# A change to a kernel

A Trainium2 kernel in raw Bass. Each change is traced through the code before it is run; then its result is given, and at the end why.

## The inputs

From the reference program:

~~~python
kernel_name = 'mk_conv_preact_d1_conv_nchw64_r2_b7154a'
_drawn_inputs = setup_inputs
def setup_inputs(seed: int=0):
    np.random.seed(seed)
    _w = jnp.asarray
    def _rec_inputs():
        import jax
        import jax.numpy as jnp
        _gk = jax.random.key(seed)
        x = -7.109e-05 + 0.9999 * jax.random.normal(jax.random.fold_in(_gk, 1), (16, 32, 128, 128), jnp.float32)
        return x
    x = _rec_inputs()
    def _L0_conv_setup():
        import jax, jax.numpy as jnp
        from jax import lax
        import numpy as np
        B, C, H, W = (16, 32, 128, 128)
        K = 3
        PAD = (K - 1) // 2
        key = jax.random.key(seed)
        ks = jax.random.split(key, 5)
        x = jax.random.normal(ks[0], (B, C, H, W), dtype=jnp.float32)
        w1 = jax.random.normal(ks[1], (C * K * K, C), dtype=jnp.float32) * 0.1
        b1 = jax.random.normal(ks[2], (C * K * K,), dtype=jnp.float32) * 0.1
        fscale = jax.random.normal(ks[3], (C,), dtype=jnp.float32) * 0.1
        conv_bias = jax.random.normal(ks[4], (C,), dtype=jnp.float32) * 0.1
        return {'x': x, 'w1': w1, 'b1': b1, 'fscale': fscale, 'conv_bias': conv_bias}
    _L0_conv_all = _L0_conv_setup()
    _L0_conv_in = {k: v for k, v in _L0_conv_all.items() if k in ('w1', 'b1', 'fscale', 'conv_bias')}
    del _L0_conv_all
    return {'x': x, 'L0_conv_w1': _L0_conv_in['w1'], 'L0_conv_b1': _L0_conv_in['b1'], 'L0_conv_fscale': _L0_conv_in['fscale'], 'L0_conv_conv_bias': _L0_conv_in['conv_bias']}
def setup_inputs(seed=0):
    import zlib
    import numpy as np
    out = dict(_drawn_inputs(seed))
    spreads = {}
    factors = {}
    for name, (base, spread) in spreads.items():
        noise = np.random.default_rng([zlib.crc32(name.encode()), seed]).standard_normal(out[name].shape)
        drawn = base * np.exp(spread * noise) if base else spread * noise
        out[name] = jnp.asarray(drawn.astype(out[name].dtype))
    for name, factor in factors.items():
        out[name] = (out[name] * factor).astype(out[name].dtype)
    return out
~~~

## The kernel

This version passes the check below. Parts that the changes do not touch are left out, as marked.

~~~python
from contextlib import ExitStack
import numpy as np
import concourse.bass as bass
from concourse import mybir
F32 = mybir.dt.float32
ALU = mybir.AluOpType
ACT = mybir.ActivationFunctionType
AX_X = mybir.AxisListType.X
B, C, H, W = 16, 32, 128, 128
TAPS = 3
PARITIES, ROWS, SLOTS = 2, 16, 4
HALF = ROWS * SLOTS
PARTS = PARITIES * HALF
GROUPS = C // SLOTS
STEP = ROWS - 2
BLOCKS = (H - 2) // STEP
COLS = W // PARITIES
STRIDE = COLS + 2
SPAN = BLOCKS * COLS
PAIRED = 7
HALVED = BLOCKS - PAIRED
BANK = 512
BANKS = 2
START = BANK - PAIRED * COLS
END = BANK + HALVED * COLS
LAID = BLOCKS * STRIDE
CONV_TILES = 3
WARM = 240
START_AHEAD, AHEAD = 4, 6
PIECES = ((0, 1), (1, BLOCKS))
IMAGE = H * W
EPS = 1e-5
TINY = 1e-18
SETS = TAPS * TAPS
MATRICES = GROUPS * TAPS
TRIPLES = HALF // TAPS
XBUFS, OBUFS = 5, 2
LOADS = 2
STORES = 2
FIRST_LOADS = 4
PAIR = 2
PAIRS = GROUPS // PAIR
INPUTS = TAPS * C + TAPS
_AT = {}
_N = 0
for _name, _width in (("average", PARTS), ("band", TAPS * HALF), ("turn", TAPS),
# ... lines 47 to 49 left out
CONST_COLS = _N
def place():
    p = np.arange(PARTS)
    return p // HALF, p % HALF // SLOTS, p % SLOTS
def phases():
    _, row, slot = place()
    return (row + slot) % TAPS
# ... lines 57 to 77 left out
    spread = np.zeros((PARTS, INPUTS), np.float32)
# ... lines 79 to 106 left out
        rows = v[:, :, :, STEP * k:STEP * k + ROWS]
        laid[:, :, :, :, :, k, 1:1 + COLS] = rows.transpose(0, 5, 3, 1, 2, 4)
    for k in range(PAIRED, BLOCKS):
        rows = w[:, :, :, STEP * k:STEP * k + ROWS].transpose(0, 3, 1, 2, 4)
# ... lines 111 to 118 left out
        first = 0 if k == 0 else 1
        last = ROWS if k == BLOCKS - 1 else ROWS - 1
        rows = slice(STEP * k + first, STEP * k + last)
# ... lines 122 to 127 left out
def build(nc, x, w1r, gate, const, out):
    with ExitStack() as ctx:
        def sb(name, shape, dt=F32):
            return ctx.enter_context(nc.sbuf_tensor(name, shape, dt))
        def ps(name, shape):
            return ctx.enter_context(nc.psum_tensor(name, shape, F32))
        def sem(name):
            return ctx.enter_context(nc.semaphore(name))
        cst = sb("cst", [PARTS, CONST_COLS])
# ... lines 137 to 149 left out
        def const_of(name):
            a, b = _AT[name]
            return cst[:, a:b]
        xs = sb("xs", [PARTS, XBUFS, GROUPS, BLOCKS, STRIDE])
# ... lines 154 to 156 left out
        pieces = sb("pieces", [PARTS, 2, GROUPS, len(PIECES), 6])
        row_stats = sb("row_stats", [PARTS, 2, GROUPS, 2])
        shift = sb("shift", [PARTS, 2, 2, GROUPS])
        moments = sb("moments", [PARTS, 2, GROUPS])
        square = sb("square", [PARTS, GROUPS])
        dev_mean = sb("dev_mean", [PARTS, GROUPS])
# ... lines 163 to 165 left out
        inv_std = sb("inv_std", [PARTS, 2, GROUPS])
# ... lines 167 to 170 left out
        def neg_mean_of(j):
            return shift[:, j % 2, 1]
        avg = sb("avg", [PARTS, GROUPS])
        avg_cols = sb("avg_cols", [PARTS, INPUTS])
# ... lines 175 to 177 left out
        conv_ps = ps("conv_ps", [128, CONV_TILES, BANKS * BANK])
# ... lines 179 to 185 left out
        first_loaded = [sem(f"first_loaded{k}") for k in range(FIRST_LOADS)]
# ... lines 187 to 190 left out
        consts_loaded = sem("consts_loaded")
        ones_set = sem("ones_set")
# ... lines 193 to 197 left out
        inv_ready = sem("inv_ready")
        last_columns_set = sem("last_columns_set")
        pieces_done = sem("pieces_done")
        counted_ready = sem("counted_ready")
        rows_done = sem("rows_done")
        mean_half = sem("mean_half")
        mean_done = sem("mean_done")
        neg_mean_ready = sem("neg_mean_ready")
        dev_ready = sem("dev_ready")
        square_ready = sem("square_ready")
        moments_ready = sem("moments_ready")
        zstats_half = sem("zstats_half")
        zstats_done = sem("zstats_done")
        zstats_copied = sem("zstats_copied")
        r_ready = sem("r_ready")
        g1_ready = sem("g1_ready")
# ... lines 214 to 222 left out
        avg_ready = sem("avg_ready")
        avg_cols_ready = sem("avg_cols_ready")
# ... lines 225 to 228 left out
        sig_ready = sem("sig_ready")
        tap_ready = sem("tap_ready")
# ... lines 231 to 241 left out
        def at_least(eng, s, value):
            if value > 0:
                eng.wait_ge(s, value)
# ... lines 245 to 253 left out
        def _(sp):
            def load(i):
                per = GROUPS // LOADS
                for h in range(LOADS):
                    if i >= XBUFS:
                        sp.wait_ge(product_ready, GROUPS * (i - XBUFS) + per * (h + 1))
                        sp.wait_ge(linear_ready, GROUPS * (i - XBUFS) + per * (h + 1))
                    sp.dma_start(xs[:, i % XBUFS, per * h:per * (h + 1)].rearrange("p g k w -> p (g k w)"),
                                 x[i][:, per * h * LAID:per * (h + 1) * LAID]).then_inc(x_loaded[i % XBUFS][h], 16)
            def load_first():
                per = GROUPS // FIRST_LOADS
                for k in range(FIRST_LOADS):
                    sp.dma_start(xs[:, 0, per * k:per * (k + 1)].rearrange("p g k w -> p (g k w)"),
                                 x[0][:, per * k * LAID:per * (k + 1) * LAID]).then_inc(first_loaded[k], 16)
            def store(i, first, count):
                sp.dma_start(out[i][:, first * SPAN:(first + count) * SPAN],
                             outs[:, i % OBUFS, first:first + count].rearrange("p g n -> p (g n)")
                             ).then_inc(outs_free[i % OBUFS], 16)
            load_first()
            sp.dma_start(gates[:].rearrange("p a g -> p (a g)"), gate).then_inc(gates_loaded, 16)
            sp.dma_start(cst[:], const).then_inc(consts_loaded, 16)
            sp.dma_start(w1s[:].rearrange("p s t -> p (s t)"), w1r).then_inc(weights_loaded, 16)
            for i in range(1, XBUFS):
                load(i)
            for i in range(B - 1):
                per = PAIRS // STORES
                for h in range(STORES):
                    sp.wait_ge(out_ready, PAIRS * i + per * (h + 1))
                    store(i, h * per * PAIR, per * PAIR)
                if i + XBUFS < B:
                    load(i + XBUFS)
            for k in range(PAIRS - 1):
                sp.wait_ge(out_ready, PAIRS * (B - 1) + k + 1)
                store(B - 1, k * PAIR, PAIR)
            for k in range(PAIR):
                sp.wait_ge(last_ready, k + 1)
                store(B - 1, (PAIRS - 1) * PAIR + k, 1)
            sp.wait_ge(outs_free[0], 16 * STORES * (B // 2))
            sp.wait_ge(outs_free[1], 16 * STORES * (B // 2 - 1) + 16 * (PAIRS - 1 + PAIR))
        @block.tensor
        def _(pe):
            pe.wait_ge(consts_loaded, 16)
            TOP, BOTTOM = slice(0, HALF), slice(HALF, PARTS)
            def average(rows, cols):
                return const_of("average")[rows, cols]
            def mean_even(j):
                pe.wait_ge(rows_done, j + 1)
                for cols in (TOP, BOTTOM):
                    nc.tensor.matmul(stat_ps[cols, 0:GROUPS], average(TOP, cols), row_stats[TOP, j % 2, :, 0],
                                     start=True, stop=False).then_inc(mean_half, 1)
            def mean_odd(j):
                pe.wait_ge(mean_half, 2 * (j - 1))
                for cols in (TOP, BOTTOM):
                    nc.tensor.matmul(stat_ps[cols, 0:GROUPS], average(BOTTOM, cols), row_stats[BOTTOM, j % 2, :, 0],
                                     start=False, stop=True).then_inc(mean_done, 1)
            def spread_even(j):
                pe.wait_ge(moments_ready, j + 1)
                for cols in (TOP, BOTTOM):
                    nc.tensor.matmul(stat_ps[cols, GROUPS:3 * GROUPS], average(TOP, cols),
                                     moments[TOP].rearrange("p a g -> p (a g)"),
                                     start=True, stop=False).then_inc(zstats_half, 1)
            def spread_odd(j):
                pe.wait_ge(zstats_half, 2 * j)
                for cols in (TOP, BOTTOM):
                    nc.tensor.matmul(stat_ps[cols, GROUPS:3 * GROUPS], average(BOTTOM, cols),
                                     moments[BOTTOM].rearrange("p a g -> p (a g)"),
                                     start=False, stop=True).then_inc(zstats_done, 1)
            def mean_whole(j):
                pe.wait_ge(rows_done, j + 1)
                nc.tensor.matmul(mean_ps, const_of("average"), row_stats[:, j % 2, :, 0],
                                 start=True, stop=True).then_inc(mean_done, 1)
            def spread_whole(j):
                pe.wait_ge(moments_ready, j + 1)
                nc.tensor.matmul(zstats_ps, const_of("average"), moments[:].rearrange("p a g -> p (a g)"),
                                 start=True, stop=True).then_inc(zstats_done, 1)
            def rows_of(rows, s, cols):
                return avg_rows[rows, s * PARTS + cols.start:s * PARTS + cols.stop]
            def averages_whole(j):
                pe.wait_ge(avg_cols_ready, j + 1)
                nc.tensor.matmul(avg_ps, avg_cols[TOP], const_of("phase")[TOP],
                                 start=True, stop=True).then_inc(avg_rows_done, 1)
            def dynamics_whole(j):
                pe.wait_ge(constants_set, 1)
                pe.wait_ge(weights_turned, TAPS)
                pe.wait_ge(avg_rows_ready, j + 1)
                for s in range(SLOTS):
                    ins = nc.tensor.matmul(sums_ps, rows_of(slice(0, INPUTS), s, slice(0, PARTS)), w1s[0:INPUTS, s],
                                           start=s == 0, stop=s == SLOTS - 1)
                ins.then_inc(dyn_done, 1)
            def averages(j):
                pe.wait_ge(avg_cols_ready, j + 1)
                for outs_of in (slice(0, HALF), slice(HALF, INPUTS)):
                    nc.tensor.matmul(stat_ps[outs_of, 128:128 + PARTS], avg_cols[TOP, outs_of], const_of("phase")[TOP],
                                     start=True, stop=True).then_inc(avg_rows_done, 1)
            def dynamics_first(j):
                at_least(pe, matrices_ready, matrix_steps(j))
                pe.wait_ge(avg_rows_ready, j + 1)
                for s in range(SLOTS):
                    for cols in (TOP, BOTTOM):
                        nc.tensor.matmul(sums_ps[cols], rows_of(TOP, s, cols), w1s[TOP, s],
                                         start=s == 0, stop=False).then_inc(dyn_half, 1)
            def dynamics_second(j):
                rest = slice(HALF, INPUTS)
                pe.wait_ge(dyn_half, 2 * SLOTS * j)
                for s in range(SLOTS):
                    for cols in (TOP, BOTTOM):
                        nc.tensor.matmul(sums_ps[cols], rows_of(rest, s, cols), w1s[rest, s],
                                         start=False, stop=s == SLOTS - 1).then_inc(dyn_done, 1)
            def tile(i, g, half):
                return conv_ps[half, (GROUPS * i + g) % CONV_TILES]
            def paired(i, g, given, taken, k, shift, start, stop):
                at = (TAPS * g + k) * HALF
                return nc.tensor.matmul(tile(i, g, taken)[:, START:BANK], taps[given, i % 2, at:at + HALF],
                                        xs[given, i % XBUFS, g, 0:PAIRED, 1 + shift:1 + shift + COLS],
                                        start=start, stop=stop)
# ... lines 369 to 386 left out
            def own_parity(i, g):
                n = GROUPS * i + g
                pe.wait_ge(to_even_done, n + 1)
                paired(i, g, TOP, TOP, 1, 0, False, True).then_inc(even_done, 1)
                pe.wait_ge(to_odd_done, n + 1)
                paired(i, g, BOTTOM, BOTTOM, 1, 0, False, True).then_inc(odd_done, 1)
            def chain(i, at):
                j = i + 1
                if j < B:
                    late = 3 if j <= 2 else 0
                    if at == 3 + late:
                        averages(j)
                    if at == 5 + late:
                        dynamics_first(j)
                    if at == 6 + late:
                        dynamics_second(j)
                if i == 0 and at == 1:
                    spread_even(1)
                if i == 0 and at == 2:
                    spread_odd(1)
                if i == 1 and at == 0:
                    spread_odd(2)
                j = i + 2
                if j < B:
                    if at == (11 if j == 2 else 9):
                        mean_even(j)
                    if at == (12 if j == 2 else 10):
                        mean_odd(j)
                    if at == (15 if j == 2 else 13):
                        spread_even(j)
                    if at == 14 and j > 2:
                        spread_odd(j)
            def keep_warm(count):
                for _ in range(count):
                    nc.tensor.matmul(conv_ps[:, CONV_TILES - 1, BANK:BANK + WARM], const_of("average")[0:HALF],
                                     cst[0:HALF, 0:WARM], start=True, stop=True)
            mean_whole(0)
            spread_whole(0)
            keep_warm(3)
            pe.wait_ge(last_columns_set, 1)
            averages_whole(0)
            dynamics_whole(0)
            keep_warm(2)
            mean_whole(1)
            keep_warm(1)
            tiles = [(i, g) for i in range(B) for g in range(GROUPS)]
            for n, (i, g) in enumerate(tiles):
                chain(i, 2 * g)
                if i == 0 and g % PAIR == 0:
                    pe.wait_ge(matrices_ready, 1 + g // PAIR + 1)
                if i > 0 and g == 0:
                    pe.wait_ge(matrices_ready, matrix_steps(i + 1))
                pe.wait_ge(centred_ready, n + 1)
                at_least(pe, product_ready, n - CONV_TILES + 1)
                across_first(i, g)
# ... lines 442 to 448 left out
        def _(dve):
            def bn(j, g):
                wait_for_x(dve, j, g)
                for k, (a, b) in enumerate(PIECES):
                    ins = nc.vector.bn_stats(pieces[:, j % 2, g, k, :], xs[:, j % XBUFS, g, a:b, 1:1 + COLS])
                ins.then_inc(pieces_done, 1)
            def rows(j):
                dve.wait_ge(pieces_done, GROUPS * (j + 1))
                dve.wait_ge(counted_ready, j + 1)
                for g in range(GROUPS):
                    ins = nc.vector.bn_aggr(row_stats[:, j % 2, g, :], pieces[:, j % 2, g].rearrange("p h s -> p (h s)"))
                ins.then_inc(rows_done, 1)
            def kept_of(j):
                return taps[:, j % 2].rearrange("p (g k m) -> p g k m", k=TAPS, m=HALF)
            bands = band_ps.rearrange("p (k m) -> p k m", m=HALF)
            def whole_triples(j, first, last):
                shape = [PARTS, last - first, TAPS, TRIPLES, TAPS]
                values = tap[:, first:last].rearrange("p g (k q) -> p g k q", q=TAPS)
                nc.vector.tensor_tensor(
                    kept_of(j)[:, first:last, :, 0:TRIPLES * TAPS].rearrange("p g k (a q) -> p g k a q", q=TAPS),
                    bands[:, :, 0:TRIPLES * TAPS].rearrange("p k (a q) -> p k a q", q=TAPS).unsqueeze(1).to_broadcast(shape),
                    values.unsqueeze(3).to_broadcast(shape), ALU.mult).then_inc(matrices_ready, 1)
            def last_column(j):
                values = tap[:].rearrange("p g (k q) -> p g k q", q=TAPS)
                nc.vector.tensor_tensor(
                    kept_of(j)[:, :, :, HALF - 1],
                    bands[:, :, HALF - 1].unsqueeze(1).to_broadcast([PARTS, GROUPS, TAPS]),
                    values[:, :, :, (HALF - 1) % TAPS], ALU.mult).then_inc(matrices_ready, 1)
            def matrices(j):
                dve.wait_ge(tap_ready, j + 1)
                at_least(dve, even_done, GROUPS * (j - 1))
                at_least(dve, odd_done, GROUPS * (j - 1))
                whole_triples(j, 0, GROUPS)
                last_column(j)
            def first_matrices():
                dve.wait_ge(tap_ready, 1)
                last_column(0)
                for k in range(PAIRS):
                    whole_triples(0, PAIR * k, PAIR * (k + 1))
            def product(i, g):
                n = GROUPS * i + g
                if g == 0:
                    dve.wait_ge(beta_ready, i + 1)
                    at_least(dve, outs_free[i % OBUFS], 16 * STORES * (i // OBUFS))
                dve.wait_ge(even_done, n + 1)
                dve.wait_ge(odd_done, n + 1)
                nc.vector.scalar_tensor_tensor(
                    out=outs[:, i % OBUFS, g].rearrange("p (k w) -> p k w", w=COLS),
                    in0=xs[:, i % XBUFS, g, :, 1:1 + COLS], scalar=beta[:, i % 2, g:g + 1],
                    in1=conv_ps[:, n % CONV_TILES, START:END].rearrange("p (k w) -> p k w", w=COLS),
                    op0=ALU.add, op1=ALU.mult).then_inc(product_ready, 1)
            def add_last(g):
                dve.wait_ge(product_ready, GROUPS * (B - 1) + g + 1)
                dve.wait_ge(linear_ready, GROUPS * (B - 1) + g + 1)
                tile = outs[:, (B - 1) % OBUFS, g]
                nc.vector.tensor_tensor(tile, tile, linear[:, g], ALU.add).then_inc(last_ready, 1)
            for g in range(GROUPS):
                bn(0, g)
            dve.wait_ge(consts_loaded, 16)
            nc.vector.tensor_copy(band_ps, const_of("band")).then_inc(constants_set, 1)
            rows(0)
            nc.vector.tensor_copy(avg_cols[:, TAPS * C:], const_of("spread")[:, TAPS * C:]).then_inc(last_columns_set, 1)
            dve.wait_ge(neg_f_ready, 1)
            nc.vector.reciprocal(inv_neg_f[:], neg_f).then_inc(inv_ready, 1)
            for g in range(GROUPS):
                bn(1, g)
            rows(1)
            first_matrices()
            for g in range(START_AHEAD):
                bn(2, g)
            def bn_ahead(j, first, last):
                if j < B:
                    for g in range(first, last):
                        bn(j, g)
            for i in range(B):
                nxt, stats = i + 1 < B, i + 2 < B
                if i == 0:
                    for g in range(START_AHEAD - 1):
                        bn(2, START_AHEAD + g)
                        product(0, g)
                    bn(2, GROUPS - 1)
                    product(0, 3)
                    rows(2)
                    bn(3, 0)
                    product(0, 4)
                    bn(3, 1)
                    product(0, 5)
                    bn(3, 2)
                    matrices(1)
                    product(0, 6)
                    bn(3, 3)
                    product(0, 7)
                    for g in range(4, AHEAD):
                        bn(3, g)
                else:
                    bn_ahead(i + 2, AHEAD, AHEAD + 1)
                    product(i, 0)
                    bn_ahead(i + 2, AHEAD + 1, GROUPS)
                    product(i, 1)
                    bn_ahead(i + 3, 0, 1)
                    if stats:
                        rows(i + 2)
                    product(i, 2)
                    bn_ahead(i + 3, 1, 2)
                    product(i, 3)
                    bn_ahead(i + 3, 2, 3)
                    product(i, 4)
                    if nxt and i > 1:
                        matrices(i + 1)
                    bn_ahead(i + 3, 3, 4)
                    product(i, 5)
                    bn_ahead(i + 3, 4, 5)
                    if i == 1:
                        matrices(2)
                    product(i, 6)
                    bn_ahead(i + 3, 5, AHEAD)
                    if i == B - 1:
                        add_last(GROUPS - 2)
                    product(i, 7)
            add_last(GROUPS - 1)
        @block.scalar
        def _(act):
            act.wait_ge(ones_set, 1)
            nc.scalar.activation(warm[:], ones[:, 0:1], ACT.Sigmoid).then_inc(table_loaded, 1)
            act.wait_ge(table_loaded, 1)
            def negative_mean(j):
                act.wait_ge(mean_done, j + 1 if j < 2 else 2 * j)
                nc.scalar.activation(neg_mean_of(j), mean_ps, ACT.Identity, scale=-1.0).then_inc(neg_mean_ready, 1)
            def fill_margins(j):
                act.wait_ge(neg_mean_ready, j + 1)
                for g in range(0, GROUPS, GROUPS // (FIRST_LOADS if j == 0 else LOADS)):
                    wait_for_x(act, j, g)
                between = xs[:, j % XBUFS].rearrange("p g k w -> p g (k w)")[:, :, STRIDE - 1:STRIDE * PAIRED + STRIDE - 1]
                between = between.rearrange("p g (k w) -> p g k w", w=STRIDE)[:, :, :, 0:2]
                nc.scalar.activation(between, neg_mean_of(j).unsqueeze(2).unsqueeze(3).to_broadcast(
                    [PARTS, GROUPS, PAIRED, 2]), ACT.Identity, scale=-1.0).then_inc(margins_ready, 1)
                nc.scalar.activation(xs[:, j % XBUFS, :, 0:BLOCKS:BLOCKS - 1, 0], neg_mean_of(j).unsqueeze(2).to_broadcast(
                    [PARTS, GROUPS, 2]), ACT.Identity, scale=-1.0).then_inc(margins_ready, 1)
            def centre(j, g):
                act.wait_ge(margins_ready, 2 * (j + 1))
                wait_for_x(act, j, g)
                whole = xs[:, j % XBUFS, g].rearrange("p k w -> p (k w)")
                nc.scalar.activation(whole, whole, ACT.Identity, bias=shift[:, j % 2, 1, g:g + 1]).then_inc(centred_ready, 1)
            def copy_stats(j):
                act.wait_ge(zstats_done, 2 * j + 1)
                nc.scalar.activation(numbers[:, j % 2, VAR], zstats_ps[:, GROUPS:], ACT.Identity,
                                     bias=eps[:, 0:1]).then_inc(zstats_copied, 1)
                nc.scalar.activation(dev_mean[:], zstats_ps[:, 0:GROUPS], ACT.Identity).then_inc(zstats_copied, 1)
            def copy_averages(j):
                act.wait_ge(avg_rows_done, 2 * j + 1)
                if j == 0:
                    act.wait_ge(rows_cleared, 1)
                nc.scalar.activation(avg_rows[0:INPUTS].rearrange("p (s w) -> p s w", w=PARTS + 1)[:, :, 0:PARTS:SLOTS],
                                     avg_ps.rearrange("p (m s) -> p s m", s=SLOTS),
                                     ACT.Identity).then_inc(avg_rows_ready, 1)
            def sigmoid(j):
                act.wait_ge(dyn_done, 2 * SLOTS * j + 1)
                at_least(act, tap_ready, j)
                nc.scalar.activation(sig[:], sums_ps, ACT.Sigmoid).then_inc(sig_ready, 1)
            def turn_weights():
                act.wait_ge(consts_loaded, 16)
                act.wait_ge(weights_loaded, 16)
                turned = w1s[:].rearrange("p s (g k q) -> p (s g) k q", k=TAPS, q=TAPS)
                for q in range(TAPS):
                    nc.scalar.activation(turned[:, :, 1, q], turned[:, :, 1, q], ACT.Identity,
                                         scale=const_of("turn")[:, q:q + 1]).then_inc(weights_turned, 1)
            def linear_part(i, g):
                n = GROUPS * i + g
                if g == 0:
                    act.wait_ge(gain_ready, i + 1)
                if g % PAIR == 0:
                    at_least(act, out_ready, PAIRS * (i - 1) + g // PAIR + 1)
                act.wait_ge(centred_ready, n + 1)
                nc.scalar.activation(linear[:, g], xs[:, i % XBUFS, g, :, 1:1 + COLS], ACT.Identity,
                                     bias=slope[:, i % 2, 1, g:g + 1], scale=slope[:, i % 2, 0, g:g + 1]).then_inc(linear_ready, 1)
            def count(j):
                act.wait_ge(consts_loaded, 16)
                act.wait_ge(pieces_done, GROUPS * (j + 1))
                nc.scalar.activation(pieces[:, j % 2, :, 1], pieces[:, j % 2, :, 1], ACT.Identity,
                                     scale=const_of("counts")).then_inc(counted_ready, 1)
            turn_weights()
            count(0)
            negative_mean(0)
            fill_margins(0)
            centre(0, 0)
            copy_stats(0)
            centre(0, 1)
            centre(0, 2)
            copy_averages(0)
            centre(0, 3)
            centre(0, 4)
            sigmoid(0)
            count(1)
            for g in range(5, GROUPS):
                centre(0, g)
            negative_mean(1)
            fill_margins(1)
            for i in range(B):
                nxt, stats = i + 1 < B, i + 2 < B
                for g in range(GROUPS):
                    if nxt and g == (4 if i < 2 else 3):
                        copy_averages(i + 1)
                    if stats and g == (5 if i == 0 else 4):
                        count(i + 2)
                    if nxt and i > 1 and g == 5:
                        sigmoid(i + 1)
                    if stats and i > 0 and g == 6:
                        negative_mean(i + 2)
                        fill_margins(i + 2)
                    if i < 2 and g == 6:
                        sigmoid(i + 1)
                    if i == 0 and g == 7:
                        negative_mean(2)
                        fill_margins(2)
                    linear_part(i, g)
                    if nxt:
                        centre(i + 1, g)
                    if i == 0 and g == 1:
                        copy_stats(1)
                    if i == 1 and g == 0:
                        copy_stats(2)
                    if stats and i > 0 and g == 7:
                        copy_stats(i + 2)
        @block.gpsimd
        def _(pool):
            nc.gpsimd.memset(ones[:], 1.0).then_inc(ones_set, 1)
            nc.gpsimd.memset(minus_half[:], -0.5).then_inc(ones_set, 1)
            nc.gpsimd.memset(eps[:], EPS).then_inc(ones_set, 1)
            nc.gpsimd.memset(shift[:, :, 0], -1.0).then_inc(ones_set, 1)
            nc.gpsimd.memset(avg_rows[:], 0.0).then_inc(rows_cleared, 1)
            pool.wait_ge(gates_loaded, 16)
            nc.gpsimd.tensor_scalar(neg_fs[:], gates[:, 0], -1.0, None, ALU.mult).then_inc(sides_ready, 1)
            nc.gpsimd.tensor_scalar(above[:], gates[:, 0], TINY, None, ALU.is_ge).then_inc(sides_ready, 1)
            nc.gpsimd.tensor_scalar(below[:], gates[:, 0], -TINY, None, ALU.is_le).then_inc(sides_ready, 1)
            pool.wait_ge(sides_ready, 3)
            nc.gpsimd.tensor_tensor(usable[:], above[:], below[:], ALU.add).then_inc(usable_ready, 1)
            pool.wait_ge(usable_ready, 1)
            nc.gpsimd.tensor_tensor(neg_fs[:], neg_fs[:], usable[:], ALU.mult).then_inc(parts_ready, 1)
            nc.gpsimd.tensor_scalar(stand_in[:], usable[:], TINY, -TINY, ALU.mult, ALU.add).then_inc(parts_ready, 1)
            pool.wait_ge(parts_ready, 2)
            nc.gpsimd.tensor_tensor(neg_f, neg_fs[:], stand_in[:], ALU.add).then_inc(neg_f_ready, 1)
            pool.wait_ge(ones_set, 4)
            pool.wait_ge(consts_loaded, 16)
            pool.wait_ge(neg_f_ready, 1)
            pool.wait_ge(inv_ready, 1)
            def fill_sides():
                nc.gpsimd.tensor_tensor(neg_fcb[:], neg_f, gates[:, 1], ALU.mult).then_inc(factors_ready, 1)
                for k in range(2):
                    nc.gpsimd.tensor_copy(numbers[:, k, CB], gates[:, 1]).then_inc(sides_filled, 1)
                pool.wait_ge(factors_ready, 1)
                nc.gpsimd.tensor_tensor(factors[:, 1], neg_fcb[:], ones[:, 0:GROUPS], ALU.add).then_inc(sides_filled, 1)
                pool.wait_ge(sides_filled, 3)
            def deviation(j):
                pool.wait_ge(zstats_copied, 2 * (j + 1))
                nc.gpsimd.tensor_tensor(inv_std[:, j % 2], numbers[:, j % 2, VAR], minus_half[:], ALU.pow).then_inc(r_ready, 1)
            def second_moments(j):
                pool.wait_ge(rows_done, j + 1)
                pool.wait_ge(neg_mean_ready, j + 1)
                nc.gpsimd.tensor_tensor(moments[:, 0], row_stats[:, j % 2, :, 0], neg_mean_of(j),
                                        ALU.add).then_inc(dev_ready, 1)
                pool.wait_ge(dev_ready, j + 1)
                nc.gpsimd.tensor_tensor(square[:], moments[:, 0], moments[:, 0], ALU.mult).then_inc(square_ready, 1)
                pool.wait_ge(square_ready, j + 1)
                nc.gpsimd.tensor_tensor(moments[:, 1], row_stats[:, j % 2, :, 1], square[:], ALU.add).then_inc(moments_ready, 1)
            def average_columns(j):
                pool.wait_ge(r_ready, j + 1)
                nc.gpsimd.tensor_tensor(avg[:], dev_mean[:], inv_std[:, j % 2], ALU.mult).then_inc(avg_ready, 1)
                pool.wait_ge(avg_ready, j + 1)
                nc.gpsimd.tensor_tensor(avg_cols[:, 0:TAPS * C].rearrange("p (a g) -> p a g", g=GROUPS),
                                        const_of("spread")[:, 0:TAPS * C].rearrange("p (a g) -> p a g", g=GROUPS),
                                        avg[:].unsqueeze(1).to_broadcast([PARTS, TAPS * SLOTS, GROUPS]),
                                        ALU.mult).then_inc(avg_cols_ready, 1)
            def scales(j):
                n = numbers[:, j % 2]
                r = inv_std[:, j % 2].unsqueeze(1).to_broadcast([PARTS, 2, GROUPS])
                nc.gpsimd.tensor_tensor(n[:, G1:GP + 1], factors[:], r, ALU.mult).then_inc(g1_ready, 1)
                pool.wait_ge(g1_ready, j + 1)
                nc.gpsimd.tensor_tensor(roots[:], n[:, VAR:G1 + 1], r, ALU.mult).then_inc(roots_ready, 1)
                nc.gpsimd.tensor_tensor(slope[:, j % 2], n[:, GP:CB + 1], shift[:, j % 2], ALU.subtract).then_inc(gain_ready, 1)
                pool.wait_ge(roots_ready, j + 1)
                nc.gpsimd.tensor_tensor(beta[:, j % 2], roots[:, 0], inv_neg_f[:], ALU.mult).then_inc(beta_ready, 1)
            def scaled_taps(j):
                pool.wait_ge(sig_ready, j + 1)
                at_least(pool, matrices_ready, matrix_steps(j))
                nc.gpsimd.tensor_tensor(tap[:], sig[:].rearrange("p (g t) -> p g t", g=GROUPS),
                                        roots[:, 1].unsqueeze(2).to_broadcast([PARTS, GROUPS, SETS]),
                                        ALU.mult).then_inc(tap_ready, 1)
            def add_pair(i, k):
                n = GROUPS * i + PAIR * (k + 1)
                pool.wait_ge(product_ready, n)
                pool.wait_ge(linear_ready, n)
                tile = outs[:, i % OBUFS, PAIR * k:PAIR * (k + 1)].rearrange("p g n -> p (g n)")
                nc.gpsimd.tensor_tensor(tile, tile, linear[:, PAIR * k:PAIR * (k + 1)].rearrange("p g n -> p (g n)"),
                                        ALU.add).then_inc(out_ready, 1)
            second_moments(0)
            fill_sides()
            deviation(0)
            average_columns(0)
            scales(0)
            scaled_taps(0)
            second_moments(1)
            deviation(1)
            average_columns(1)
            for i in range(B):
                nxt, stats = i + 1 < B, i + 2 < B
                if nxt:
                    scales(i + 1)
                add_pair(i, 0)
                if nxt and i > 1:
                    scaled_taps(i + 1)
                if stats and i > 0:
                    second_moments(i + 2)
                if i < 2:
                    scaled_taps(i + 1)
                add_pair(i, 1)
                if i == 0:
                    second_moments(2)
                if stats and i > 0:
                    deviation(i + 2)
                    average_columns(i + 2)
                add_pair(i, 2)
                if i == 0:
                    deviation(2)
                    average_columns(2)
                if i < B - 1:
                    add_pair(i, 3)
def kernel(x, L0_conv_w1, L0_conv_b1, L0_conv_fscale, L0_conv_conv_bias):
    from concourse import bacc
    from concourse.bass_utils import run_bass_kernel_spmd
    w1r, gate = lay_out_weights(np.asarray(L0_conv_w1), np.asarray(L0_conv_b1), np.asarray(L0_conv_fscale),
                                np.asarray(L0_conv_conv_bias))
    arrays = {"x": lay_out_image(np.asarray(x)), "w1r": w1r, "gate": gate, "const": constants()}
    nc = bacc.Bacc("TRN2", target_bir_lowering=False, num_devices=1)
    ins = [nc.dram_tensor(n, a.shape, mybir.dt.from_np(a.dtype), kind="ExternalInput").ap() for n, a in arrays.items()]
    out = nc.dram_tensor("out", (B, PARTS, GROUPS * SPAN), F32, kind="ExternalOutput").ap()
# ... lines 784 to 786 left out
~~~

## The check

Each version is built for the chip and then run in the instruction-level simulator with its race detector on. The run must end, and the outputs must be finite and agree with the reference within bounds. A version can fail by a data race, a semaphore race, a deadlock, NaN or inf, wrong values, a read of memory that it has not written, or a refusal by the build. The simulator fills memory that was never written with NaN and refuses most reads of bytes that still belong to an earlier tile. The race detector takes semaphore waits and drains, with what follows from them, as order. Queue order serves between TensorE's matmuls and transposes, except in the row-tile case below; on another engine it does not order a compute instruction's write after an earlier compute instruction's read, whatever the distance. It also counts as data races, when nothing orders them, two engines on one PSUM bank and 32-partition quadrant, reads included; two matmuls from different row tiles of one tiling mode into one bank and quadrant; and two Pool instructions in which different Q7 cores both read or both write the same 16 partitions, the cores being counted from each operand's start partition. A wait on an engine's compute instruction covers its earlier compute instructions. Most reads of SBUF or PSUM bytes last written under another tensor's name are refused, padding included.

## Change 1, to the kernel above

~~~diff
--- before.py
+++ after.py
@@ -25,8 +25,8 @@
 END = BANK + HALVED * COLS
 LAID = BLOCKS * STRIDE
 CONV_TILES = 3
-WARM = 240
-START_AHEAD, AHEAD = 4, 6
+WARM = 176
+AHEAD = 6
 PIECES = ((0, 1), (1, BLOCKS))
 IMAGE = H * W
 EPS = 1e-5
@@ -37,7 +37,7 @@
 XBUFS, OBUFS = 5, 2
 LOADS = 2
 STORES = 2
-FIRST_LOADS = 4
+FIRST_LOADS = 8
 PAIR = 2
 PAIRS = GROUPS // PAIR
 INPUTS = TAPS * C + TAPS
@@ -292,7 +292,6 @@
             sp.wait_ge(outs_free[1], 16 * STORES * (B // 2 - 1) + 16 * (PAIRS - 1 + PAIR))
         @block.tensor
         def _(pe):
-            pe.wait_ge(consts_loaded, 16)
             TOP, BOTTOM = slice(0, HALF), slice(HALF, PARTS)
             def average(rows, cols):
                 return const_of("average")[rows, cols]
@@ -302,7 +301,7 @@
                     nc.tensor.matmul(stat_ps[cols, 0:GROUPS], average(TOP, cols), row_stats[TOP, j % 2, :, 0],
                                      start=True, stop=False).then_inc(mean_half, 1)
             def mean_odd(j):
-                pe.wait_ge(mean_half, 2 * (j - 1))
+                pe.wait_ge(mean_half, 2 * j)
                 for cols in (TOP, BOTTOM):
                     nc.tensor.matmul(stat_ps[cols, 0:GROUPS], average(BOTTOM, cols), row_stats[BOTTOM, j % 2, :, 0],
                                      start=False, stop=True).then_inc(mean_done, 1)
@@ -329,6 +328,7 @@
             def rows_of(rows, s, cols):
                 return avg_rows[rows, s * PARTS + cols.start:s * PARTS + cols.stop]
             def averages_whole(j):
+                pe.wait_ge(last_columns_set, 1)
                 pe.wait_ge(avg_cols_ready, j + 1)
                 nc.tensor.matmul(avg_ps, avg_cols[TOP], const_of("phase")[TOP],
                                  start=True, stop=True).then_inc(avg_rows_done, 1)
@@ -390,45 +390,56 @@
                 paired(i, g, TOP, TOP, 1, 0, False, True).then_inc(even_done, 1)
                 pe.wait_ge(to_odd_done, n + 1)
                 paired(i, g, BOTTOM, BOTTOM, 1, 0, False, True).then_inc(odd_done, 1)
+            MEAN = {1: (0, 1), 2: (0, 14), 3: (1, 11)}
+            SPREAD = {1: (0, 3), 2: (1, 2), 3: (1, 15)}
+            AVERAGES = {1: (0, 9), 2: (1, 6), 3: (2, 4)}
+            DYNAMICS = {1: (0, 11), 2: (1, 8), 3: (2, 6)}
+            def following(place):
+                i, at = place
+                return (i + (at + 1) // (2 * GROUPS), (at + 1) % (2 * GROUPS))
             def chain(i, at):
-                j = i + 1
-                if j < B:
-                    late = 3 if j <= 2 else 0
-                    if at == 3 + late:
+                for j in range(i + 1, min(i + 3, B)):
+                    mean = MEAN.get(j, (j - 2, 9))
+                    spread = SPREAD.get(j, (j - 2, 13))
+                    dynamics = DYNAMICS.get(j, (j - 1, 5))
+                    if (i, at) == AVERAGES.get(j, (j - 1, 3)):
                         averages(j)
-                    if at == 5 + late:
+                    if (i, at) == dynamics:
                         dynamics_first(j)
-                    if at == 6 + late:
+                    if (i, at) == following(dynamics):
                         dynamics_second(j)
-                if i == 0 and at == 1:
-                    spread_even(1)
-                if i == 0 and at == 2:
-                    spread_odd(1)
-                if i == 1 and at == 0:
-                    spread_odd(2)
-                j = i + 2
-                if j < B:
-                    if at == (11 if j == 2 else 9):
+                    if (i, at) == mean:
                         mean_even(j)
-                    if at == (12 if j == 2 else 10):
+                    if (i, at) == following(mean):
                         mean_odd(j)
-                    if at == (15 if j == 2 else 13):
+                    if (i, at) == spread:
                         spread_even(j)
-                    if at == 14 and j > 2:
+                    if (i, at) == following(spread):
                         spread_odd(j)
-            def keep_warm(count):
+            def keep_warm(weights, moving, count):
                 for _ in range(count):
-                    nc.tensor.matmul(conv_ps[:, CONV_TILES - 1, BANK:BANK + WARM], const_of("average")[0:HALF],
-                                     cst[0:HALF, 0:WARM], start=True, stop=True)
+                    nc.tensor.matmul(conv_ps[:, CONV_TILES - 1, BANK:BANK + WARM], weights, moving, start=True, stop=True)
+            first = xs[:, 0, 0].rearrange("p k w -> p (k w)")
+            pe.wait_ge(first_loaded[0], 16)
+            for g in range(GROUPS + 1):
+                at_least(pe, pieces_done, g)
+                keep_warm(first[:, 0:PARTS], first[:, 0:WARM], 1)
+            pe.wait_ge(consts_loaded, 16)
+            still = (const_of("average"), cst[:, 0:WARM])
             mean_whole(0)
+            keep_warm(*still, 1)
             spread_whole(0)
-            keep_warm(3)
-            pe.wait_ge(last_columns_set, 1)
+            keep_warm(*still, 4)
+            pe.wait_ge(r_ready, 1)
+            keep_warm(*still, 1)
             averages_whole(0)
+            keep_warm(*still, 1)
             dynamics_whole(0)
-            keep_warm(2)
-            mean_whole(1)
-            keep_warm(1)
+            keep_warm(*still, 2)
+            pe.wait_ge(sig_ready, 1)
+            keep_warm(*still, 1)
+            pe.wait_ge(tap_ready, 1)
+            keep_warm(*still, 1)
             tiles = [(i, g) for i in range(B) for g in range(GROUPS)]
             for n, (i, g) in enumerate(tiles):
                 chain(i, 2 * g)
@@ -453,7 +464,6 @@
                     ins = nc.vector.bn_stats(pieces[:, j % 2, g, k, :], xs[:, j % XBUFS, g, a:b, 1:1 + COLS])
                 ins.then_inc(pieces_done, 1)
             def rows(j):
-                dve.wait_ge(pieces_done, GROUPS * (j + 1))
                 dve.wait_ge(counted_ready, j + 1)
                 for g in range(GROUPS):
                     ins = nc.vector.bn_aggr(row_stats[:, j % 2, g, :], pieces[:, j % 2, g].rearrange("p h s -> p (h s)"))
@@ -480,11 +490,30 @@
                 at_least(dve, odd_done, GROUPS * (j - 1))
                 whole_triples(j, 0, GROUPS)
                 last_column(j)
-            def first_matrices():
-                dve.wait_ge(tap_ready, 1)
-                last_column(0)
-                for k in range(PAIRS):
+            def first_matrices(first, last):
+                for k in range(first, last):
                     whole_triples(0, PAIR * k, PAIR * (k + 1))
+            def first_count():
+                dve.wait_ge(pieces_done, GROUPS)
+                nc.vector.tensor_scalar(pieces[:, 0, :, 1], pieces[:, 0, :, 1], const_of("counts"), None,
+                                        ALU.mult).then_inc(counted_ready, 1)
+            def first_moments():
+                dve.wait_ge(rows_done, 1)
+                dve.wait_ge(neg_mean_ready, 1)
+                nc.vector.tensor_tensor(moments[:, 0], row_stats[:, 0, :, 0], neg_mean_of(0), ALU.add).then_inc(dev_ready, 1)
+                dve.wait_ge(dev_ready, 1)
+                nc.vector.tensor_tensor(square[:], moments[:, 0], moments[:, 0], ALU.mult).then_inc(square_ready, 1)
+                dve.wait_ge(square_ready, 1)
+                nc.vector.tensor_tensor(moments[:, 1], row_stats[:, 0, :, 1], square[:], ALU.add).then_inc(moments_ready, 1)
+            def first_averages():
+                dve.wait_ge(zstats_copied, 2)
+                dve.wait_ge(r_ready, 1)
+                nc.vector.tensor_tensor(avg[:], dev_mean[:], inv_std[:, 0], ALU.mult).then_inc(avg_ready, 1)
+                dve.wait_ge(avg_ready, 1)
+                nc.vector.tensor_tensor(avg_cols[:, 0:TAPS * C].rearrange("p (a g) -> p a g", g=GROUPS),
+                                        const_of("spread")[:, 0:TAPS * C].rearrange("p (a g) -> p a g", g=GROUPS),
+                                        avg[:].unsqueeze(1).to_broadcast([PARTS, TAPS * SLOTS, GROUPS]),
+                                        ALU.mult).then_inc(avg_cols_ready, 1)
             def product(i, g):
                 n = GROUPS * i + g
                 if g == 0:
@@ -505,16 +534,24 @@
             for g in range(GROUPS):
                 bn(0, g)
             dve.wait_ge(consts_loaded, 16)
+            first_count()
+            rows(0)
             nc.vector.tensor_copy(band_ps, const_of("band")).then_inc(constants_set, 1)
-            rows(0)
             nc.vector.tensor_copy(avg_cols[:, TAPS * C:], const_of("spread")[:, TAPS * C:]).then_inc(last_columns_set, 1)
+            first_moments()
             dve.wait_ge(neg_f_ready, 1)
             nc.vector.reciprocal(inv_neg_f[:], neg_f).then_inc(inv_ready, 1)
-            for g in range(GROUPS):
+            for g in range(4):
                 bn(1, g)
+            first_averages()
+            for g in range(4, GROUPS):
+                bn(1, g)
+            dve.wait_ge(tap_ready, 1)
+            last_column(0)
+            first_matrices(0, 1)
             rows(1)
-            first_matrices()
-            for g in range(START_AHEAD):
+            first_matrices(1, PAIRS)
+            for g in range(3):
                 bn(2, g)
             def bn_ahead(j, first, last):
                 if j < B:
@@ -523,23 +560,31 @@
             for i in range(B):
                 nxt, stats = i + 1 < B, i + 2 < B
                 if i == 0:
-                    for g in range(START_AHEAD - 1):
-                        bn(2, START_AHEAD + g)
+                    for g in range(5):
                         product(0, g)
-                    bn(2, GROUPS - 1)
-                    product(0, 3)
+                        bn(2, 3 + g)
+                    product(0, 5)
                     rows(2)
-                    bn(3, 0)
-                    product(0, 4)
-                    bn(3, 1)
-                    product(0, 5)
+                    matrices(1)
+                    for g in range(6, GROUPS):
+                        bn(3, g - 6)
+                        product(0, g)
                     bn(3, 2)
-                    matrices(1)
-                    product(0, 6)
                     bn(3, 3)
-                    product(0, 7)
-                    for g in range(4, AHEAD):
-                        bn(3, g)
+                elif i == 1:
+                    for g in range(4):
+                        product(1, g)
+                        bn(3, 4 + g)
+                    rows(3)
+                    product(1, 4)
+                    bn(4, 0)
+                    product(1, 5)
+                    bn(4, 1)
+                    matrices(2)
+                    product(1, 6)
+                    bn_ahead(4, 2, 4)
+                    product(1, 7)
+                    bn_ahead(4, 4, AHEAD)
                 else:
                     bn_ahead(i + 2, AHEAD, AHEAD + 1)
                     product(i, 0)
@@ -553,13 +598,11 @@
                     product(i, 3)
                     bn_ahead(i + 3, 2, 3)
                     product(i, 4)
-                    if nxt and i > 1:
+                    if nxt:
                         matrices(i + 1)
                     bn_ahead(i + 3, 3, 4)
                     product(i, 5)
                     bn_ahead(i + 3, 4, 5)
-                    if i == 1:
-                        matrices(2)
                     product(i, 6)
                     bn_ahead(i + 3, 5, AHEAD)
                     if i == B - 1:
@@ -568,11 +611,11 @@
             add_last(GROUPS - 1)
         @block.scalar
         def _(act):
-            act.wait_ge(ones_set, 1)
+            act.wait_ge(ones_set, 4)
             nc.scalar.activation(warm[:], ones[:, 0:1], ACT.Sigmoid).then_inc(table_loaded, 1)
             act.wait_ge(table_loaded, 1)
             def negative_mean(j):
-                act.wait_ge(mean_done, j + 1 if j < 2 else 2 * j)
+                act.wait_ge(mean_done, 2 * j + 1)
                 nc.scalar.activation(neg_mean_of(j), mean_ps, ACT.Identity, scale=-1.0).then_inc(neg_mean_ready, 1)
             def fill_margins(j):
                 act.wait_ge(neg_mean_ready, j + 1)
@@ -627,48 +670,41 @@
                 nc.scalar.activation(pieces[:, j % 2, :, 1], pieces[:, j % 2, :, 1], ACT.Identity,
                                      scale=const_of("counts")).then_inc(counted_ready, 1)
             turn_weights()
-            count(0)
             negative_mean(0)
             fill_margins(0)
             centre(0, 0)
             copy_stats(0)
-            centre(0, 1)
-            centre(0, 2)
+            for g in range(1, 5):
+                centre(0, g)
             copy_averages(0)
-            centre(0, 3)
-            centre(0, 4)
+            centre(0, 5)
             sigmoid(0)
+            centre(0, 6)
             count(1)
-            for g in range(5, GROUPS):
-                centre(0, g)
-            negative_mean(1)
-            fill_margins(1)
+            centre(0, 7)
+            COPY_STATS = {1: (0, 1), 2: (1, 2)}
+            COPY_AVERAGES = {1: (0, 4), 2: (1, 4)}
+            COUNT = {2: (0, 6), 3: (1, 5)}
+            SIGMOID = {1: (0, 6), 2: (1, 6)}
+            MEAN = {1: (0, 0), 2: (1, 1), 3: (1, 7)}
             for i in range(B):
-                nxt, stats = i + 1 < B, i + 2 < B
+                nxt = i + 1 < B
                 for g in range(GROUPS):
-                    if nxt and g == (4 if i < 2 else 3):
-                        copy_averages(i + 1)
-                    if stats and g == (5 if i == 0 else 4):
-                        count(i + 2)
-                    if nxt and i > 1 and g == 5:
-                        sigmoid(i + 1)
-                    if stats and i > 0 and g == 6:
-                        negative_mean(i + 2)
-                        fill_margins(i + 2)
-                    if i < 2 and g == 6:
-                        sigmoid(i + 1)
-                    if i == 0 and g == 7:
-                        negative_mean(2)
-                        fill_margins(2)
+                    for j in range(i + 1, min(i + 3, B)):
+                        if (i, g) == COPY_STATS.get(j, (j - 1, 0)):
+                            copy_stats(j)
+                        if (i, g) == COPY_AVERAGES.get(j, (j - 1, 3)):
+                            copy_averages(j)
+                        if (i, g) == COUNT.get(j, (j - 2, 4)):
+                            count(j)
+                        if (i, g) == SIGMOID.get(j, (j - 1, 5)):
+                            sigmoid(j)
+                        if (i, g) == MEAN.get(j, (j - 2, 6)):
+                            negative_mean(j)
+                            fill_margins(j)
                     linear_part(i, g)
                     if nxt:
                         centre(i + 1, g)
-                    if i == 0 and g == 1:
-                        copy_stats(1)
-                    if i == 1 and g == 0:
-                        copy_stats(2)
-                    if stats and i > 0 and g == 7:
-                        copy_stats(i + 2)
         @block.gpsimd
         def _(pool):
             nc.gpsimd.memset(ones[:], 1.0).then_inc(ones_set, 1)
@@ -690,7 +726,6 @@
             pool.wait_ge(ones_set, 4)
             pool.wait_ge(consts_loaded, 16)
             pool.wait_ge(neg_f_ready, 1)
-            pool.wait_ge(inv_ready, 1)
             def fill_sides():
                 nc.gpsimd.tensor_tensor(neg_fcb[:], neg_f, gates[:, 1], ALU.mult).then_inc(factors_ready, 1)
                 for k in range(2):
@@ -740,10 +775,9 @@
                 tile = outs[:, i % OBUFS, PAIR * k:PAIR * (k + 1)].rearrange("p g n -> p (g n)")
                 nc.gpsimd.tensor_tensor(tile, tile, linear[:, PAIR * k:PAIR * (k + 1)].rearrange("p g n -> p (g n)"),
                                         ALU.add).then_inc(out_ready, 1)
-            second_moments(0)
             fill_sides()
             deviation(0)
-            average_columns(0)
+            pool.wait_ge(inv_ready, 1)
             scales(0)
             scaled_taps(0)
             second_moments(1)
@@ -754,24 +788,27 @@
                 if nxt:
                     scales(i + 1)
                 add_pair(i, 0)
-                if nxt and i > 1:
+                if nxt and i != 1:
                     scaled_taps(i + 1)
                 if stats and i > 0:
                     second_moments(i + 2)
-                if i < 2:
-                    scaled_taps(i + 1)
+                if i == 1:
+                    scaled_taps(2)
                 add_pair(i, 1)
-                if i == 0:
-                    second_moments(2)
-                if stats and i > 0:
+                if stats and i > 1:
                     deviation(i + 2)
                     average_columns(i + 2)
                 add_pair(i, 2)
+                if i == 1:
+                    deviation(3)
+                    average_columns(3)
+                if i == 0:
+                    second_moments(2)
+                if i < B - 1:
+                    add_pair(i, 3)
                 if i == 0:
                     deviation(2)
                     average_columns(2)
-                if i < B - 1:
-                    add_pair(i, 3)
 def kernel(x, L0_conv_w1, L0_conv_b1, L0_conv_fscale, L0_conv_conv_bias):
     from concourse import bacc
     from concourse.bass_utils import run_bass_kernel_spmd
~~~

### Trace

1. Hunks in order.
 - Constants: WARM 240 to 176, START_AHEAD removed, FIRST_LOADS 4 to 8 (eight `first_loaded` semaphores, one group each).
 - PE head: the `consts_loaded` wait moves down; `mean_odd` waits `2 * j`; `averages_whole` gains the `last_columns_set` wait.
 - `chain` becomes table-driven: `mean_even/odd(1)` replaces `mean_whole(1)` on stat_ps.
 - `keep_warm` takes its operands as arguments; nine calls read xs[:, 0, 0]; they write conv_ps tile 2, columns 512 to 687.
 - DVE: `rows` loses the `pieces_done` wait; `first_count`, `first_moments` and `first_averages` arrive (pieces, moments, square, avg, avg_cols); the bn/product order changes.
 - ACT: waits `ones_set` 4; `negative_mean` waits `2 * j + 1`; `count(0)` goes; placement tables.
 - Pool: the early `inv_ready` wait moves; `second_moments(0)` and `average_columns(0)` go; the loop is reordered.

2. Do the mean counts still fit? `mean_whole(0)` adds 1 to `mean_done`, and each later j adds 2, so after j the value is 2j+1: 1, 3, 5, and 31 for j = 15. `negative_mean` waits exactly that. `mean_half` gets 2 per j from j = 1, so `2 * j` is right. `zstats_done` was already 2j+1.

3. Places in `chain`. j=1: mean at (0,1),(0,2), spread (0,3),(0,4), averages (0,9), dynamics (0,11),(0,12). j=2: (0,14),(0,15); (1,2),(1,3); (1,6); (1,8),(1,9). j=3: (1,11),(1,12); (1,15),(2,0), where `following` wraps and `range(i + 1, ...)` at i=2 still holds 3; (2,4); (2,6),(2,7). j=4 uses defaults from (2,9). For j = 15 the mean falls at (13,9) and dynamics at (14,5). Each occurs once in ascending order, given that the odd `at` call lies among lines partly left out.

4. Does ACT read stat_ps while PE writes it? `spread_even(1)` waits `moments_ready` 2, which follows `neg_mean_ready` 2, the ACT read. `averages(1)` waits `avg_cols_ready` 2, which follows `zstats_copied` 4. `mean_even(2)` comes after `dynamics_first(1)`, which waited `avg_rows_ready` 2. The same links hold for j=3. The row-tile switch from TOP to BOTTOM is covered by `mean_half` and `zstats_half`. The exact aliases of `mean_ps` and `band_ps` are left out.

5. The warm matmuls read xs[:, 0, 0] after `first_loaded[0]` reaches 16; 176 is inside LAID = 594 columns, and the DMA writes whole rows, margins included. Can ACT overwrite them too early? `fill_margins(0)` waits `neg_mean_ready` 1, which follows `mean_whole(0)`, later on PE than all nine. The tile 2 writes precede n=2, and `pe.wait_ge(mean_half, 2)` at (0,2) covers them: closed.

6. `counted_ready` has two incrementers now. DVE adds the first, and `rows(0)` waits 1. ACT `count(1)` waits `pieces_done` 16, whose increments come from bn(1, ·), issued behind that wait on DVE. No foreign increment can meet the wait early. `first_count` itself waits `pieces_done` 8, and `count(j)` waits `GROUPS * (j + 1)`, so the wait removed from `rows` follows from `counted_ready`.

7. Pieces reuse on DVE, a write after an earlier read. bn(2, ·) overwrites slot 0 after `dve.wait_ge(rows_done, 1)`. bn(3,0) follows `matrices(1)`, whose `tap_ready` 2 comes through dynamics(1) from `rows_done` 2. bn(4,0) follows product(1, ·), and PE waited `rows_done` 3 at (0,14). bn(5,0) follows product(2,1), behind PE (1,11), which waited `rows_done` 4. All ordered.

8. DVE's new functions. `first_moments` waits `rows_done`, `neg_mean_ready`, `dev_ready` and `square_ready` between dependent ops. `first_averages` waits `zstats_copied` 2, `r_ready` 1 and `avg_ready` 1. All are Vector ops on SBUF. Pool's later writes to moments (`neg_mean_ready` 2, behind `spread_whole(0)` on PE) and avg (`r_ready` 2, behind spread(1)) are ordered after these readers.

9. Pool prologue, by hand. The new stream is `fill_sides()`, `deviation(0)`, `pool.wait_ge(inv_ready, 1)`, `scales(0)`. `deviation(0)` waits `zstats_copied` 2, then writes `inv_std[:, 0]` and increments `r_ready`. `scales(0)` begins with no wait: `r = inv_std[:, j % 2]...` and `tensor_tensor(n[:, G1:GP + 1], factors[:], r, ALU.mult)` reads those bytes. Which wait orders that read after the write?

10. In the old stream `average_columns(0)` stood between the two, and its first line was `pool.wait_ge(r_ready, j + 1)`. Removing that call removed the wait. What remains is `inv_ready`. DVE raises it at `nc.vector.reciprocal(inv_neg_f[:], neg_f)`, after waiting `neg_f_ready` 1 and, through `first_moments`, `neg_mean_ready` and its own counts. DVE's own `r_ready` wait is in `first_averages`, issued after the reciprocal and four bn calls. So `inv_ready` can be 1 before `deviation(0)` has even started, and says nothing of its completion.

11. Does the queue supply the order? The two instructions are adjacent Pool engine instructions, with only an already satisfiable wait between them. The Trainium skill's GPSIMD page says completion gates what waits on the semaphore and does not hold back the next Pool instruction; its stale-read measurement concerns partitions of a different core. Here both operands start at partition 0, so each core reads its own partitions, and that page's hardware case is not the exact one. The check, however, counts semaphore waits and drains as order and, between compute instructions, grants queue order to TensorE's matmuls and transposes alone, except in the row-tile case. The kernel's other immediate Pool dependencies each have a wait, such as `usable_ready`, `parts_ready`, `dev_ready`, `g1_ready`, `roots_ready`. This read after write has none.

12. Later trips: `scales(1)` follows `average_columns(1)`, with `r_ready` 2; `scales(2)` follows `average_columns(2)` at the end of i=0, with `r_ready` 3; `scales(3)` follows `average_columns(3)` in i=1. Only j=0 is open. `roots` is also computed from `r`, behind `g1_ready` 1; that increment belongs to a later Pool instruction, so it may cover `deviation(0)`, but the first `scales(0)` read is already made.

13. Could a deadlock come before it? PE waits `r_ready` 1 after `spread_whole(0)`; Pool reaches `deviation(0)` without needing `inv_ready`. DVE `first_averages` waits the same `r_ready`. `sig_ready` and `tap_ready` follow from `averages_whole`, ACT `copy_averages(0)`, `dynamics_whole` and Pool `scaled_taps(0)`. ACT reaches `count(1)` after `sigmoid(0)`, and bn(1,7) does not need it. PE (0,1) waits `rows_done` 2, raised after `first_matrices(0, 1)`, whose `tap_ready` 1 does not depend on that place. No cycle shows in the prologue.

14. Weighing: the counts, banks and reuse distances close. The one open place is the Pool read of `inv_std[:, 0]` in `scales(0)`, next after its write, with no semaphore wait that implies `r_ready` 1. It holds on every schedule and comes in the prologue, before any output. The forecast is a data race on `inv_std`.

Verdict before the run: it fails with a data race (chance of passing: 10 in 100).

### Result

The version failed with a data race.

~~~text
RaceCondition: Single-core race (core 0)
READ(inv_std) without proper synchronization with prior op WRITE(inv_std) which is Pool instruction #22, but this READ is only synchronized with Pool instructions through #21.
Prior Instruction I-4925 :  PL TensorTensor wait:S[zstats_copied]>=2 out=[dt.float32@inv_std_set:[[16, 128], [1, 8]]] in=[dt.float32@numbers_set:[[64, 128], [1, 8]], dt.float32@minus_half_set:[[8, 128], [1, 8]]] op=AluOpType.pow  update:S[r_ready]++1
Current Instruction I-4927 :  PL TensorTensor wait:S[inv_ready]>=1 out=[dt.float32@numbers_set+8:[[64, 128], [1, 16]]] in=[dt.float32@factors_set:[[16, 128], [1, 16]], dt.float32@inv_std_set:[[16, 128], [0, 2], [1, 8]]] op=AluOpType.mult  update:S[g1_ready]++1
~~~

## Trying a fix

Steps 9 to 11 found this: Pool instruction #22 is `deviation(0)`, I-4925, and the reader I-4927 opens `scales(0)`, covered only through #21. A repair supplies `r_ready` 1 between them; placed in the prologue, it serves j=0 alone, since step 12 clears later trips.

~~~diff
--- before.py
+++ after.py
@@ -778,4 +778,5 @@
             fill_sides()
             deviation(0)
+            pool.wait_ge(r_ready, 1)
             pool.wait_ge(inv_ready, 1)
             scales(0)
~~~

The wait counts the increment that `deviation(0)` itself raises, so the read of `inv_std` follows its write. It cannot deadlock: the producer is already issued and needs only `zstats_copied` 2. The next increment of `r_ready` comes from `deviation(1)`, behind this wait. The remaining risk is a second fault hidden by the first, perhaps where banks and helpers rest on left-out lines; the printed chains of `zstats_copied`, `tap_ready` and `rows_done` appear to close. Chance of passing: 85 in 100.

The patched version deadlocked.

~~~text
DeadlockException: Deadlock detected!
simulate(): machine quiescent with 16 timeline(s) still parked — deadlock:
  Core 0: ACT waits for an instruction of its own.
  Core 0: ACT is stuck at I-4002 (EventSemaphore, just before kernel.py:634): margins_ready (Sem152) is 4 and must be >= 6. ACT I-4009 (Activation, kernel.py:626) would add 1, but comes 4 instructions after this wait, on the same engine; 27 more instructions would add to it.
  Core 0: SP is stuck at I-74 (DMACopy, kernel.py:269): out_ready (Sem170) is 3 and must be >= 4. PL I-4976 (TensorTensor, kernel.py:776) would add 1, but comes 4 instructions after I-4969, where PL is stuck; 59 more instructions would add to it.
[cut]
~~~

### A second try, on top of the first

The race on `inv_std` no longer shows; the run reaches a deadlock which that race had hidden. ACT waits at I-4002 for `margins_ready` 6, has 4, and its own I-4009 would add one, four instructions later. `fill_margins` adds two per image, so 6 needs `fill_margins(2)`. The change's ACT table puts it at (1, 1) through `MEAN`, yet `centre(2, 0)` runs at (1, 0), after `linear_part(1, 0)`, and waits `2 * (j + 1)` = 6. Before the change it stood at i=0, g=7. Pool and SP likely follow: `second_moments(2)` needs `neg_mean_ready` 3 ahead of `add_pair(0, 3)`, the fourth `out_ready`. The repair must put the entry no later than (1, 0); that place, checked before `linear_part`, is the smallest move. Entries 1, 3 and the default already precede their first `centre`.

~~~diff
--- before.py
+++ after.py
@@ -687,5 +687,5 @@
             COUNT = {2: (0, 6), 3: (1, 5)}
             SIGMOID = {1: (0, 6), 2: (1, 6)}
-            MEAN = {1: (0, 0), 2: (1, 1), 3: (1, 7)}
+            MEAN = {1: (0, 0), 2: (1, 0), 3: (1, 7)}
             for i in range(B):
                 nxt = i + 1 < B
~~~

At (1, 0) ACT now fills the margins of image 2 before `centre(2, 0)`. It waits `mean_done` 5, raised by `mean_odd(2)` at PE (0, 15), which needs `rows_done` 3 and centring already issued, nothing from ACT's later places. The next writer of that PSUM area, `spread_even(2)`, still waits `moments_ready` 3. A further hidden fault in the reordered first trips remains possible, though their printed waits appear to close. Chance of passing: 84 in 100.

The patched version passed the check.

The pass confirms both patches together: the Pool wait cures the race, and the ACT entry cures the deadlock that the run of the first try exposed. The Pool wait adds no order beyond what the code needs. `scales(0)` again waits for `deviation(0)`, and ACT waits for `mean_odd(2)` one place sooner, ahead of `linear_part(1, 0)`, which does not itself need it. The second try's place (0, 15) for `mean_odd(2)` rests on a call of `chain` among the left-out lines. The moved entry was not tested alone, and the patched version was not run on a chip.

## Why change 1 failed

The rule is the check's: queue order serves between TensorE's matmuls and transposes, except in the row-tile case, and not between Pool's compute instructions, so on Pool a compute instruction's read after an earlier one's write needs a semaphore wait or a drain that covers the write. Before the change, the first line of `average_columns(0)` gave `scales(0)` that protection.

What a chip does without the wait was not run. The Trainium skill's GPSIMD page measures stale reads of partitions that a different core wrote. Here both operands cover 128 partitions from partition 0, so each core reads its own share and that measured case does not arise.

The second fault follows another rule: an engine executes its waits in program order, so a wait whose count needs an increment from a later instruction on the same engine is never satisfied. Before the change, `fill_margins(2)` stood ahead of `centre(2, 0)` on ACT.

The trace in hindsight. The verdict of a data race was right. Step 10 decided it: the wait on `r_ready` left with `average_columns(0)`; steps 9 and 11 give the pair that the message names, and the result settles step 11's question as far as the check goes.

Step 14 is false where it says that the counts close and where it calls the read of `inv_std` "The one open place". ACT's `MEAN` table also held a deadlock on `margins_ready`, which the race in the prologue hid until the first try removed it.

Step 3 relied on partly left-out lines for the odd `at` call, and step 4 on unseen aliases. Step 13 looked for a cycle in the prologue alone and did not trace ACT's tables into the loop, where the deadlock lay; the patched version has both places mended.

To carry over. When a helper call moves from one engine to another, list the semaphore waits inside it and check which later instructions on the old engine relied on them, here `scales(0)` on the `r_ready` wait of `average_columns(0)`. When calls are moved into a table of places, check on each engine that every wait comes after those calls on the same engine whose increments its count needs, here `centre(2, 0)` after `fill_margins(2)`.
